# Deeper x tile ring (four to eight slots, half of them in the freed raw-weight buffers), with the sync queue and first-norm schedule rearranged around it

A Trainium2 kernel in raw Bass, reviewed for correctness before it was run.

## The reference

~~~python
import numpy as np
import jax
import jax.numpy as jnp
def _softmax(x, axis=-1):
    return jax.nn.softmax(x, axis=axis)
def _gelu(x):
    return jax.nn.gelu(x, approximate=True)
def _silu(x):
    return jax.nn.silu(x)
def _sigmoid(x):
    return jax.nn.sigmoid(x)
def _layernorm(x, axis=-1, eps=1e-05):
    m = jnp.mean(x, axis=axis, keepdims=True)
    v = jnp.var(x, axis=axis, keepdims=True)
    return (x - m) / jnp.sqrt(v + eps)
def _scatter_add(tgt, idx, src, axis=0):
    return tgt.at[idx].add(src)
def _segment_sum(src, seg, n):
    return jax.ops.segment_sum(src, seg, n)
kernel_name = 'mk_xattn_ffn_d1_seqx_r2_228e2e'
def setup_inputs(seed: int=0):
    np.random.seed(seed)
    _w = jnp.asarray
    def _rec_inputs():
        import jax
        import jax.numpy as jnp
        _rk = jax.random.key(seed)
        x = -0.000125 + 0.9999 * jax.random.normal(jax.random.fold_in(_rk, 1), (8, 1024, 1024), jnp.float32)
        _lenS = 1024 - jax.random.randint(jax.random.fold_in(_rk, 7), (8,), 0, max(1, 1024 // 4) + 1, jnp.int32)
        _lenS2 = 64 - jax.random.randint(jax.random.fold_in(_rk, 8), (8,), 0, max(1, 64 // 4) + 1, jnp.int32)
        _ctx_2048P = jax.random.normal(jax.random.fold_in(_rk, 11), (8, 16, 1024), jnp.float32)
        _ctx_2048c = jax.random.dirichlet(jax.random.fold_in(_rk, 511), 0.3 * jnp.ones((16,), jnp.float32), (8, 64))
        _ctx_2048t = jnp.einsum('bsk,bkd->bsd', _ctx_2048c, _ctx_2048P)
        _ctx_2048t = _ctx_2048t * jax.lax.rsqrt(jnp.mean(jnp.square(_ctx_2048t)) + 1e-12) * 0.953939
        ctx_2048 = -0.000514642 + 1.00011 * (_ctx_2048t + 0.3 * jax.random.normal(jax.random.fold_in(_rk, 611), (8, 64, 1024), jnp.float32))
        _validS = jnp.arange(1024)[None, :] < _lenS[:, None]
        _validS2 = jnp.arange(64)[None, :] < _lenS2[:, None]
        _causal = jnp.tril(jnp.ones((1024, 1024), dtype=bool))
        mask_BxS2_bk0 = jnp.logical_not(jnp.broadcast_to(_validS2[:, :], (8, 64)))
        return (x, ctx_2048, mask_BxS2_bk0)
    x, ctx_2048, mask_BxS2_bk0 = _rec_inputs()
    def _L0_xattn_setup():
        import jax, jax.numpy as jnp
        import numpy as np
        key = jax.random.key(seed)
        k1, k2, k3 = jax.random.split(key, 3)
        B, S, D, M = (8, 1024, 1024, 128)
        hidden_states = jax.random.normal(k1, (B, S, D), dtype=jnp.float32)
        memory_tokens = jax.random.normal(k2, (B, M, D), dtype=jnp.float32)
        memory_mask = jax.random.randint(k3, (B, M), 0, 2).astype(jnp.bool_)
        return {'hidden_states': hidden_states, 'memory_tokens': memory_tokens, 'memory_mask': memory_mask}
    _L0_xattn_all = _L0_xattn_setup()
    _L0_xattn_in = {k: v for k, v in _L0_xattn_all.items() if k in ()}
    del _L0_xattn_all
    def _L0_ffn_setup():
        import jax, jax.numpy as jnp
        import numpy as np
        NUM_EXPERTS = 8
        RANK = 16
        TOP_K = 2
        SCALING = 32.0 / RANK
        IN_F = 1024
        OUT_F = 1024
        key = jax.random.key(seed)
        k1, k2, k3, k4, k5 = jax.random.split(key, 5)
        B, T = (4, 1024)
        x = jax.random.normal(k1, (B, T, IN_F), dtype=jnp.float32)
        bound_w = 1.0 / np.sqrt(IN_F)
        weight = jax.random.uniform(k2, (OUT_F, IN_F), jnp.float32, -bound_w, bound_w)
        lora_A = jax.random.uniform(k3, (NUM_EXPERTS, RANK, IN_F), jnp.float32, -bound_w, bound_w)
        lora_B = 0.02 * jax.random.normal(k4, (NUM_EXPERTS, OUT_F, RANK), dtype=jnp.float32)
        router_w = jax.random.uniform(k5, (NUM_EXPERTS, IN_F), jnp.float32, -bound_w, bound_w)
        return {'x': x, 'weight': weight, 'lora_A': lora_A, 'lora_B': lora_B, 'router_w': router_w}
    _L0_ffn_all = _L0_ffn_setup()
    _L0_ffn_in = {k: v for k, v in _L0_ffn_all.items() if k in ('weight', 'lora_A', 'lora_B', 'router_w')}
    del _L0_ffn_all
    return {'x': x, 'ctx_2048': ctx_2048, 'mask_BxS2_bk0': mask_BxS2_bk0, 'L0_ffn_weight': _L0_ffn_in['weight'], 'L0_ffn_lora_A': _L0_ffn_in['lora_A'], 'L0_ffn_lora_B': _L0_ffn_in['lora_B'], 'L0_ffn_router_w': _L0_ffn_in['router_w']}
def reference(x, ctx_2048, mask_BxS2_bk0, L0_ffn_weight, L0_ffn_lora_A, L0_ffn_lora_B, L0_ffn_router_w):
    import jax
    import jax.numpy as jnp
    def _L0_xattn_ref(hidden_states, memory_tokens, memory_mask):
        import jax, jax.numpy as jnp
        import numpy as np
        B, S, D = hidden_states.shape
        scale = 1.0 / jnp.sqrt(jnp.asarray(D, hidden_states.dtype))
        scores = jnp.einsum('bsd,bmd->bsm', hidden_states, memory_tokens) * scale
        neg_inf = jnp.asarray(-1e+30, scores.dtype)
        scores = jnp.where(memory_mask[:, None, :], scores, neg_inf)
        attn = jax.nn.softmax(scores, axis=-1)
        readout = jnp.einsum('bsm,bmd->bsd', attn, memory_tokens)
        valid_b = jnp.any(memory_mask, axis=-1)
        out = jnp.where(valid_b[:, None, None], readout, jnp.zeros_like(readout))
        return out
    def _L0_ffn_ref(x, weight, lora_A, lora_B, router_w):
        import jax, jax.numpy as jnp
        import numpy as np
        NUM_EXPERTS = 8
        RANK = 16
        TOP_K = 2
        SCALING = 32.0 / RANK
        IN_F = 1024
        OUT_F = 1024
        B, T, D = x.shape
        N = B * T
        base = jnp.einsum('btd,od->bto', x, weight)
        logits = jnp.einsum('btd,ed->bte', x, router_w)
        probs = jax.nn.softmax(logits, axis=-1)
        topk_vals, topk_idx = jax.lax.top_k(probs, TOP_K)
        topk_vals = topk_vals / topk_vals.sum(axis=-1, keepdims=True)
        w_dense = jnp.zeros((N, NUM_EXPERTS), dtype=x.dtype).at[jnp.arange(N)[:, None], topk_idx.reshape(N, TOP_K)].set(topk_vals.reshape(N, TOP_K))
        x_flat = x.reshape(N, D)
        Ax = jnp.einsum('nd,erd->ner', x_flat, lora_A)
        expert_out = jnp.einsum('ner,ne,eor->no', Ax, w_dense, lora_B) * SCALING
        return base + expert_out.reshape(B, T, OUT_F)
    x = x + _L0_xattn_ref(_layernorm(x, axis=-1), ctx_2048, mask_BxS2_bk0)
    x = x + _L0_ffn_ref(_layernorm(x, axis=-1), L0_ffn_weight, L0_ffn_lora_A, L0_ffn_lora_B, L0_ffn_router_w)
    return x
_drawn_inputs = setup_inputs
def setup_inputs(seed=0):
    import zlib
    import numpy as np
    out = dict(_drawn_inputs(seed))
    spreads = {}
    factors = {}
    for name, (base, spread) in spreads.items():
        noise = np.random.default_rng([zlib.crc32(name.encode()), seed]).standard_normal(out[name].shape)
        drawn = base * np.exp(spread * noise) if base else spread * noise
        out[name] = jnp.asarray(drawn.astype(out[name].dtype))
    for name, factor in factors.items():
        out[name] = (out[name] * factor).astype(out[name].dtype)
    return out
~~~

## The kernel before

This version passed the check below.

Parts that the change does not touch are left out, as marked.

~~~python
import concourse.bass as bass
from concourse import mybir
from contextlib import ExitStack
def xattn_lora_moe_kernel(
    nc: bass.Bass,
    x_in: bass.AP,
    xT_in: bass.AP,
    ctx_in: bass.AP,
    ctxT_in: bass.AP,
    wT_in: bass.AP,
    bT_in: bass.AP,
    out: bass.AP,
):
    f32 = mybir.dt.float32
    f32r = mybir.dt.float32r
    u8 = mybir.dt.uint8
    u32 = mybir.dt.uint32
    ALU = mybir.AluOpType
    ACT = mybir.ActivationFunctionType
    AX = mybir.AxisListType
    P = 128
    NT, _, D = x_in.shape
    NB, _, _, M = ctxT_in.shape
    ER, O = bT_in.shape
    WC = wT_in.shape[2]
    LR = WC - O
    E = LR - ER
    R = ER // E
    C = D // P
    HC = C // 2
    H = 512
    TPB = NT // NB
    CW = ctx_in.shape[2]
    T2 = 2 * P
    XS = 4
    Q = 4
    QP = P // Q
    DQ = D // Q
    EQ = E // Q
    TS = 2
    QS = Q // TS
    EPS = 1e-5
    SCALING = 2.0
    SCALE = float(D) ** -0.5
    MASKED = 1e30
    assert D == 2 * H and O == 2 * H and M * 2 == P and ER == P and TPB % XS == 0
    SIDE = WC // 6 * 2
    W0 = O - 2 * SIDE
    GROUPS = [(0, W0 + LR), (W0 + LR, SIDE), (W0 + LR + SIDE, SIDE)]
    OUTS = [(0, W0), (W0, SIDE), (W0 + SIDE, SIDE)]
    G = len(GROUPS)
    WPARTS = 4
    CP = C // WPARTS
    LAST = (NB - 1, TPB - 1)
    def count(tile, per, more=0):
        b, j = tile
        return b * (TPB * per) + (j * per + more)
    def after(tile, n):
        return (tile[0], tile[1] + n)
    def exists(tile):
        return not isinstance(tile[0], int) or tile[0] * TPB + tile[1] < NT
    def slot(tile):
        return tile[1] % XS
    def pairs(tile, per, more=0):
        b, j = tile
        return b * (TPB // 2 * per) + (j // 2 * per + more)
    stack = ExitStack()
    with stack:
        def sb(name, shape, dt=f32):
            return stack.enter_context(nc.sbuf_tensor(name, shape, dt))
        def ps(name, shape):
            return stack.enter_context(nc.psum_tensor(name, shape, f32))
        def sem(name):
            return stack.enter_context(nc.semaphore(name))
# ... lines 75 to 77 left out
        b_lo = sb("b_lo", [P, O], f32r)
        w_raw = [sb(f"w_raw{i}", [P, C, GROUPS[0][1]]) for i in range(2)]
        b_raw = w_raw[1][:, 0:3, :].rearrange("p c n -> p (c n)")[:, 0:O]
        ctxT = sb("ctxT", [P, C, 2 * M], f32r)
        ctx_hi = sb("ctx_hi", [P, D], f32r)
# ... lines 83 to 85 left out
        ctxT_raw = sb("ctxT_raw", [P, C, M])
        ctxT_centred = sb("ctxT_centred", [P, C, M])
        ctx_sum = sb("ctx_sum", [P, M])
        mask_f = sb("mask_f", [P, M])
        mask_bias = sb("mask_bias", [P, M])
        any_valid = sb("any_valid", [P, 1])
        x = sb("x", [P, XS, D])
        xn = sb("xn", [P, D])
        xq = sb("xq", [P, Q, DQ])
        xT_raw = sb("xT_raw", [P, 2, 2, C, P])
        xT_hi = sb("xT_hi", [P, 2, C, P], f32r)
        xT_lo = sb("xT_lo", [P, 2, C, P], f32r)
        sT = sb("sT", [P, T2])
# ... lines 99 to 109 left out
        rstd1 = sb("rstd1", [P, 1])
        first_stats1 = sb("first_stats1", [P, 12])
        first_mean_var1 = sb("first_mean_var1", [P, 2])
        stats2 = sb("stats2", [P, 12])
        mean_var2 = sb("mean_var2", [P, 2])
        var_eps2 = sb("var_eps2", [P, 1])
        rstd2 = sb("rstd2", [P, 1])
        neg_mean2 = sb("neg_mean2", [P, 1])
        shift2 = sb("shift2", [P, 1])
        s_part = sb("s_part", [P, M])
        s_all = sb("s_all", [P, M])
# ... lines 121 to 132 left out
        gate_inv = sb("gate_inv", [P, 1])
        gate_b = sb("gate_b", [P, E])
        w_dense = sb("w_dense", [P, E])
        h = sb("h", [P, ER])
        hT_hi = sb("hT_hi", [P, P], f32r)
        hT_lo = sb("hT_lo", [P, P], f32r)
        hq = w_raw[0][:, C - 1, 0:P]
        eq = w_raw[0][:, C - 1, P:2 * P]
        e_raw = w_raw[0][:, C - 1, 2 * P:3 * P]
        sq = w_raw[0][:, C - 2, 0:T2]
        s_raw = w_raw[0][:, C - 3, 0:T2].rearrange("p (i k c) -> p i k c", i=Q, k=2)
        base_ps = [[ps(f"base_ps{g}_{k}", [P, H]) for k in range(2 if g == 0 else 1)] for g in range(G)]
        s_ps = ps("s_ps", [P, H])
        h_ps = ps("h_ps", [P, H])
        ro_ps = ps("ro_ps", [P, D])
        st_ps = ro_ps[:, 0:2 * M]
        et_ps = ro_ps[:, H:H + P]
        def base_bank(tile, g):
            return base_ps[g][tile[1] % len(base_ps[g])]
        def lr_ps(tile):
            return base_bank(tile, 0)[:, W0:W0 + LR]
        def first_x2T(tile, i):
            if tile == (0, 0):
                return base_bank(tile, 1 + i)[:, :]
            return base_bank(tile, 0)[:, :] if i == 0 else h_ps[:, :]
        def first_e(i):
            return e_split[:, :].rearrange("p (r j) -> p j r", j=Q)[:, 2 * i:2 * i + 2, :]
        def by_blocks(t):
            return t.rearrange("p (j r) -> p j r", r=QP)
        def half(t, i):
            return t[:, i * H:(i + 1) * H]
        def chunks(t, i):
            return t[:, i * HC:(i + 1) * HC, :].rearrange("p c n -> p (c n)")
        def w_columns(t, g):
            c0, n = GROUPS[g]
            return t[:, :, c0:c0 + n]
        def w_part(t, g, r):
            return w_columns(t, g)[:, r * CP:(r + 1) * CP, :]
        def raw_part(g, r):
            return w_raw[g % 2][:, r * CP:(r + 1) * CP, 0:GROUPS[g][1]]
        x_loaded = [sem(f"x_loaded{s}") for s in range(XS)]
        stored = [sem(f"stored{s}") for s in range(XS)]
        xT_loaded = [[sem(f"xT_loaded{k}_{i}") for i in range(2)] for k in range(2)]
        ctxT_loaded = sem("ctxT_loaded")
        ctxT_rest_loaded = sem("ctxT_rest_loaded")
        xT_rest_loaded = [sem(f"xT_rest_loaded{i}") for i in range(2)]
        x_rest_loaded = [sem(f"x_rest_loaded{i}") for i in range(2)]
        ctx_loaded = sem("ctx_loaded")
        ctx_rest_loaded = sem("ctx_rest_loaded")
# ... lines 182 to 185 left out
        CONSTANTS = E + 4
# ... lines 187 to 245 left out
        FREE = 2 * G
        out_done = sem("out_done")
        block = stack.enter_context(nc.Block())
        def w_low(engine, g, r):
            engine.wait_ge(w_hi_done[g], r + 1)
            engine.tensor_tensor(w_part(w_lo, g, r), raw_part(g, r), w_part(w_hi, g, r).bitcast(f32),
                                 ALU.subtract).then_inc(w_split[g][r], 1)
        def first_ctx_low(engine, i, done):
            engine.wait_ge(ctx_hi_done, 1)
            engine.tensor_tensor(half(ctx_lo, i), half(ctx_raw, i), half(ctx_hi, i).bitcast(f32),
                                 ALU.subtract).then_inc(done, 1)
        def e_exchange(engine, tile, i0):
            engine.wait_ge(eq_done, count(tile, 1, 1 - 4))
            for i in range(i0, i0 + 2):
                engine.dma_start(e_raw[:, i * QP:(i + 1) * QP], eq[i * QP:(i + 1) * QP, :]).then_inc(e_loaded, 16)
        def ctx_low(engine, b):
            engine.wait_ge(ctx_hi_done, b + 1)
            engine.tensor_tensor(ctx_lo[:, :], ctx_raw[:, 0:D], ctx_hi[:, :].bitcast(f32),
                                 ALU.subtract).then_inc(ctx_split, 1)
        @block.sync
        def _(sp):
            def load_x(tile):
                b, j = tile
                sp.dma_start(x[:, slot(tile), :], x_in[b * TPB + j]).then_inc(x_loaded[slot(tile)], 16)
            def load_xT(tile):
                b, j = tile
                k = j // 2 % 2
                for i in range(2):
                    sp.dma_start(xT_raw[:, k, i], xT_in[b * TPB + (j + i)]).then_inc(xT_loaded[k][i], 16)
            def load_ctx(b):
                sp.dma_start(ctx_raw[:, :], ctx_in[b]).then_inc(ctx_loaded, 16)
            def load_w(g, r):
                sp.dma_start(raw_part(g, r), w_part(wT_in, g, r)).then_inc(w_loaded[g][r], 16)
            def load_ctxT(b):
                sp.dma_start(ctxT_raw[:, :, :], ctxT_in[b]).then_inc(ctxT_loaded, 16)
            def store(tile):
                b, j = tile
                sp.wait_ge(out_done, count(tile, G, FREE + G))
                sp.dma_start(out[b * TPB + j], x[:, slot(tile), :]).then_inc(stored[slot(tile)], 16)
            def exchange(tile):
                sp.wait_ge(xn_done, count(tile, 1, 1))
                for a in range(Q):
                    sp.dma_start(xq[a * QP:(a + 1) * QP, :, :],
                                 xn[:, a * DQ:(a + 1) * DQ]).then_inc(xq_loaded, 16)
            sp.dma_start(ctxT_raw[:, 0:HC, :], ctxT_in[0][:, 0:HC, :]).then_inc(ctxT_loaded, 16)
            sp.dma_start(xT_raw[:, 0, 0, 0:HC, :], xT_in[0][:, 0:HC, :]).then_inc(xT_loaded[0][0], 16)
            sp.dma_start(x[:, 0, 0:H], x_in[0][:, 0:H]).then_inc(x_loaded[0], 16)
            sp.dma_start(ctx_raw[:, 0:H], ctx_in[0][:, 0:H]).then_inc(ctx_loaded, 16)
            sp.dma_start(xT_raw[:, 0, 1, 0:HC, :], xT_in[1][:, 0:HC, :]).then_inc(xT_loaded[0][1], 16)
            sp.dma_start(x[:, 1, 0:H], x_in[1][:, 0:H]).then_inc(x_loaded[1], 16)
            for g in range(2):
                for r in range(WPARTS):
                    load_w(g, r)
            load_xT((0, 2))
            for r in range(WPARTS):
                sp.wait_ge(w_split[0][r], 1)
                load_w(2, r)
            load_x((0, 2))
            load_x((0, 3))
            for r in range(WPARTS):
                sp.wait_ge(w_split[1][r], 1)
            sp.dma_start(b_raw, bT_in).then_inc(b_loaded, 16)
            load_xT((0, 4))
            def h_exchange(tile):
                sp.wait_ge(hq_done, count(tile, 1, 1 - 2))
                for i in range(Q):
                    sp.dma_start(h[:, i * QP:(i + 1) * QP], hq[i * QP:(i + 1) * QP, :]).then_inc(h_loaded, 16)
            def s_exchange(tile):
                sp.wait_ge(sq_done, pairs(tile, 1, 1 - 2))
                for i in range(Q):
                    sp.dma_start(s_raw[:, i].rearrange("p k c -> p (k c)"),
                                 sq[i * QP:(i + 1) * QP, :]).then_inc(s_loaded, 16)
            def step(tile, first=False):
                b, j = tile
                store(tile)
                if exists(after(tile, 2)) and not first:
                    exchange(after(tile, 2))
                if exists(after(tile, 3)) and not first:
                    e_exchange(sp, after(tile, 3), 2)
                if exists(after(tile, 1)) and not first:
                    h_exchange(after(tile, 1))
                if exists(after(tile, XS)):
                    sp.wait_ge(stored[slot(tile)], b * (16 * TPB // XS) + 16 * (j // XS + 1))
                    load_x(after(tile, XS))
                if first:
                    sp.wait_ge(xT_split, pairs((0, 2), 2, 2))
                    load_xT((0, 6))
                if j % 2 == 1 and exists(after(tile, 7)):
                    sp.wait_ge(xT_split, pairs(after(tile, 3), 2, 2))
                    load_xT(after(tile, 7))
                if j % 2 == 0 and exists(after(tile, 4)):
                    s_exchange(after(tile, 4))
                if j == 0 and exists((b, TPB)):
                    sp.wait_ge(ctx_split, b + 1)
                    sp.wait_ge(mask_step, b * 3 + 3)
                    load_ctx(b + 1)
                    sp.wait_ge(ctx_centred, b + 1)
                    load_ctxT(b + 1)
            for j in range(TPB):
                step((0, j), first=(j == 0))
            with sp.Fori(1, NB - 1) as b:
                for j in range(TPB):
                    step((b, j))
            for j in range(TPB - 1):
                step((NB - 1, j))
            for g in range(G):
                o0, n = OUTS[g]
                sp.wait_ge(out_done, count(LAST, G, FREE + g + 1))
                sp.dma_start(out[NT - 1][:, o0:o0 + n], x[:, slot(LAST), o0:o0 + n]).then_inc(stored[slot(LAST)], 16)
            for s in range(XS):
                sp.wait_ge(stored[s], 16 * NT // XS + (16 * (G - 1) if s == slot(LAST) else 0))
        @block.gpsimd
        def _(pool):
            pool.memset(one_dth[:, :], 1.0 / D).then_inc(constants_ready, 1)
            pool.memset(ident[:, :], 0.0).then_inc(ident_zeroed, 1)
# ... lines 361 to 367 left out
            pool.wait_ge(constants_ready, CONSTANTS)
            def norm1(tile):
                pool.wait_ge(ln1_step, count(tile, 2, 2))
                pool.tensor_tensor(var_eps1[:, :], sum_sq1[:, :], eps_sum[:, :], ALU.add).then_inc(var_eps1_done, 1)
                pool.wait_ge(var_eps1_done, count(tile, 1, 1))
                pool.tensor_tensor(rstd1[:, :], var_eps1[:, :], neg_half[:, :], ALU.pow).then_inc(rstd1_done, 1)
            def norm2(tile):
                pool.wait_ge(ln2_step, count(tile, 4, 4))
                pool.tensor_tensor(rstd2[:, :], var_eps2[:, :], neg_half[:, :], ALU.pow).then_inc(rstd2_done, 1)
                pool.wait_ge(neg_mean2_done, count(tile, 1, 1))
                pool.wait_ge(rstd2_done, count(tile, 1, 1))
                pool.tensor_tensor(shift2[:, :], neg_mean2[:, :], rstd2[:, :], ALU.mult).then_inc(shift2_done, 1)
            def step(tile):
                if exists(after(tile, 2)):
                    norm1(after(tile, 2))
                    norm2(after(tile, 2))
            norm1((0, 0))
            first_ctx_low(pool, 0, first_ctx_half)
            pool.wait_ge(xT_split, 2)
            w_low(pool, 0, 0)
            norm2((0, 0))
            norm1((0, 1))
            pool.wait_ge(x2T_hi_done, 1)
            w_low(pool, 0, 3)
            pool.wait_ge(w_split[1][3], 1)
            w_low(pool, 1, 2)
            norm2((0, 1))
            pool.wait_ge(h_done, 1)
            w_low(pool, 2, 0)
            norm1((0, 2))
            norm1((0, 3))
            norm2((0, 2))
            norm2((0, 3))
            for j in range(2, TPB):
                step((0, j))
            with pool.Fori(1, NB - 1) as b:
                for j in range(TPB):
                    step((b, j))
            for j in range(TPB):
                step((NB - 1, j))
        @block.scalar
        def _(act):
# ... lines 410 to 412 left out
            def ctx_high(b):
                act.wait_ge(ctx_loaded, b * 16 + 16)
                if isinstance(b, int) and b == 0:
                    act.wait_ge(ctx_rest_loaded, 16)
                act.wait_ge(readout_done, count((b, 0), 2))
                act.copy(ctx_hi[:, :], ctx_raw[:, 0:D]).then_inc(ctx_hi_done, 1)
            def norm1_mean(tile):
                b, j = tile
                xs = x[:, slot(tile), :]
                junk = x2T[:, :, :].rearrange("p c n -> p (c n)")
                act.wait_ge(x_loaded[slot(tile)], b * (16 * TPB // XS) + 16 * (j // XS + 1))
                if isinstance(b, int) and tile == (0, 0):
                    act.wait_ge(x_rest_loaded[0], 16)
                act.wait_ge(rstd1_done, count(tile, 1))
                if not isinstance(b, int) or b > 0 or j > 1:
                    act.wait_ge(x2T_split, count(tile, 2, -2))
                act.activation(junk, xs, ACT.Identity, scale=-1.0 / D, accum_out=neg_mean1[:, :]).then_inc(ln1_step, 1)
            def norm1_squares(tile):
                xs = x[:, slot(tile), :]
                junk = x2T[:, :, :].rearrange("p c n -> p (c n)")
                act.wait_ge(ln1_step, count(tile, 2, 1))
                act.activation(junk, xs, ACT.Square, bias=neg_mean1[:, :], accum_out=sum_sq1[:, :]).then_inc(ln1_step, 1)
            def xT_high(tile, i):
                b, j = tile
                k = j // 2 % 2
                act.wait_ge(xT_loaded[k][i], b * (16 * TPB // 4) + 16 * (j // 4 + 1))
                if isinstance(b, int) and tile == (0, 0):
                    act.wait_ge(xT_rest_loaded[i], 16)
                act.wait_ge(sT_done, pairs(tile, 1))
# ... lines 442 to 446 left out
            def softmax_exp(tile):
                act.wait_ge(softmax_step, count(tile, 5, 3))
                act.wait_ge(eq_done, count(tile, 1, -4))
                act.activation(e_all[:, :], s_all[:, :], ACT.Exp, bias=neg_max[:, :],
                               accum_out=e_sum[:, :]).then_inc(exp_done, 1)
                act.activation(e_split[:, 0:M], s_all[:, :], ACT.Exp, bias=neg_max[:, :]).then_inc(exp_done, 1)
            def eT_copy(tile):
                act.wait_ge(e_loaded, count(tile, 16 * Q, 16 * Q * (1 - 4)))
                act.wait_ge(readout_done, count(tile, 2))
                act.copy(eT[:, :], e_raw).then_inc(eT_copied, 1)
            def first_softmax_exp(tile):
# ... lines 458 to 460 left out
                act.wait_ge(eT_done, count(tile, 1))
                act.activation(e_all[:, :], s_all[:, :], ACT.Exp, bias=neg_max[:, :],
                               accum_out=e_sum[:, :]).then_inc(exp_done, 1)
                act.activation(first_e(0), by_blocks(s_all[:, :]), ACT.Exp, bias=neg_max[:, :]).then_inc(exp_done, 1)
            def first_eT_copy(tile):
                act.wait_ge(eT_done, count(tile, 1, 1))
                act.wait_ge(readout_done, count(tile, 2))
                act.copy(eT[:, :], et_ps).then_inc(eT_copied, 1)
            def norm2(tile):
                act.wait_ge(shift2_done, count(tile, 1, 1))
                act.wait_ge(x2T_done, count(tile, TS))
                act.activation(xn[:, :], x[:, slot(tile), :], ACT.Identity, bias=shift2[:, :],
                               scale=rstd2[:, :]).then_inc(xn_done, 1)
            def x2T_high(tile):
                act.wait_ge(x2T_done, count(tile, TS, TS))
                for i in range(2):
                    act.copy(chunks(xT2_hi[:, tile[1] % 2], i), chunks(x2T, i)).then_inc(x2T_hi_done, 1)
            def gate_exp(tile):
                act.wait_ge(router_step, count(tile, 7, 1))
                act.activation(gate_num[:, :], top8[:, 0:1], ACT.Exp, bias=top8[:, 1:2],
                               scale=-1.0).then_inc(gate_exp_done, 1)
            def hT_high(tile):
# ... lines 483 to 493 left out
                act.copy(sT[:, P:T2], s_ps[:, P:T2]).then_inc(sT_copied, 1)
            def first_norm2(tile):
                act.wait_ge(shift2_done, count(tile, 1, 1))
                act.wait_ge(x2T_done, count(tile, TS))
                for i, done in enumerate([first_xn_half, xn_done]):
                    act.activation(half(xn, i).rearrange("p (c a n) -> p a c n", a=Q, n=QP),
                                   x[:, slot(tile), :].rearrange("p (a c n) -> p a c n", a=Q, n=QP)[:, :, i * HC:(i + 1) * HC],
                                   ACT.Identity, bias=shift2[:, :], scale=rstd2[:, :]).then_inc(done, 1)
            def first_x2T_high(tile):
                for i in range(2):
                    act.wait_ge(x2T_done, count(tile, TS, i + 1))
                    act.copy(chunks(xT2_hi[:, tile[1] % 2], i), first_x2T(tile, i)).then_inc(x2T_hi_done, 1)
            def b_high():
                act.wait_ge(b_loaded, 16)
                act.copy(b_hi[:, :], b_raw).then_inc(b_hi_done, 1)
            def w_high(g, r):
                act.wait_ge(w_loaded[g][r], 16)
                act.copy(w_part(w_hi, g, r), raw_part(g, r)).then_inc(w_hi_done[g], 1)
            def step(tile):
                b, j = tile
                nxt, nxt2 = after(tile, 1), after(tile, 2)
                if exists(nxt2):
                    norm1_mean(nxt2)
                    norm1_squares(nxt2)
                if exists(nxt):
                    norm2(nxt)
                if exists(nxt2):
                    softmax_exp(nxt2)
                gate_exp(tile)
                if exists(nxt2):
                    e_exchange(act, nxt2, 0)
                if j == TPB - 2 and exists((b, TPB)):
                    ctx_high(b + 1)
                if j == TPB - 4 and exists((b, TPB)):
                    ctxT_high(b + 1)
                if exists(nxt2):
                    eT_copy(nxt2)
                hT_high(tile)
                if exists(nxt):
                    x2T_high(nxt)
                if j % 2 == 1 and exists(after(tile, 5)):
                    for i in range(2):
                        xT_high(after(tile, 5), i)
            act.dma_start(ctxT_raw[:, HC:C, :], ctxT_in[0][:, HC:C, :]).then_inc(ctxT_rest_loaded, 16)
            act.dma_start(xT_raw[:, 0, 0, HC:C, :], xT_in[0][:, HC:C, :]).then_inc(xT_rest_loaded[0], 16)
            act.dma_start(x[:, 0, H:D], x_in[0][:, H:D]).then_inc(x_rest_loaded[0], 16)
            act.dma_start(ctx_raw[:, H:CW], ctx_in[0][:, H:CW]).then_inc(ctx_rest_loaded, 16)
            act.dma_start(xT_raw[:, 0, 1, HC:C, :], xT_in[1][:, HC:C, :]).then_inc(xT_rest_loaded[1], 16)
            act.dma_start(x[:, 1, H:D], x_in[1][:, H:D]).then_inc(x_rest_loaded[1], 16)
            act.wait_ge(constants_ready, CONSTANTS)
            act.copy(gate_num[:, :], neg_half[:, :]).then_inc(tables_loaded, 1)
            xT_high((0, 0), 0)
            ctxT_high(0)
            norm1_mean((0, 0))
            norm1_squares((0, 0))
            first_sT_copy()
            ctx_high(0)
# ... lines 551 to 573 left out
            first_x2T_high((0, 1))
            norm1_mean((0, 2))
            norm1_squares((0, 2))
            sT_copy((0, 2))
            b_high()
            first_softmax_exp((0, 2))
            first_hT_high((0, 0))
            first_eT_copy((0, 2))
            norm1_mean((0, 3))
            norm1_squares((0, 3))
            for i in range(2):
                xT_high((0, 4), i)
            gate_exp((0, 1))
            first_norm2((0, 2))
            first_softmax_exp((0, 3))
            first_x2T_high((0, 2))
            first_hT_high((0, 1))
            first_eT_copy((0, 3))
            for i in range(2):
                xT_high((0, 6), i)
            for j in range(2, TPB):
                step((0, j))
            with act.Fori(1, NB - 1) as b:
                for j in range(TPB):
                    step((b, j))
            for j in range(TPB):
                step((NB - 1, j))
        @block.vector
        def _(dve):
            def mask(b):
                if b == 0:
                    dve.wait_ge(ctx_rest_loaded, 16)
                else:
                    dve.wait_ge(ctx_loaded, b * 16 + 16)
                dve.tensor_copy(mask_f[:, :], mask_raw).then_inc(mask_step, 1)
# ... lines 609 to 624 left out
                dve.wait_ge(ctxT_hi_done, b + 1)
                dve.tensor_tensor(ctxT[:, :, M:2 * M], ctxT_centred[:, :, :], ctxT[:, :, 0:M].bitcast(f32),
                                  ALU.subtract).then_inc(ctxT_split, 1)
            def first_norm1_stats():
                for i, loaded in enumerate([x_loaded[1], x_rest_loaded[1]]):
                    dve.wait_ge(loaded, 16)
                    dve.bn_stats(first_stats1[:, 6 * i:6 * i + 6], half(x[:, 1, :], i)).then_inc(first_ln1_step, 1)
                dve.wait_ge(first_ln1_step, 2)
                dve.sem_inc(waits_alone, 1)
                dve.bn_aggr(first_mean_var1[:, :], first_stats1[:, :]).then_inc(first_ln1_step, 1)
                dve.wait_ge(first_ln1_step, 3)
                dve.wait_ge(var_eps1_done, 1)
                dve.tensor_scalar(sum_sq1[:, :], first_mean_var1[:, 1:2], float(D), None, ALU.mult).then_inc(ln1_step, 2)
            def first_x2T_low(tile):
                for i in range(2):
                    dve.wait_ge(x2T_hi_done, count(tile, 2, i + 1))
                    dve.tensor_tensor(chunks(xT2_lo[:, tile[1] % 2], i), first_x2T(tile, i),
                                      chunks(xT2_hi[:, tile[1] % 2], i).bitcast(f32), ALU.subtract).then_inc(x2T_split, 1)
            def b_low():
                dve.wait_ge(b_hi_done, 1)
                dve.tensor_tensor(b_lo[:, :], b_raw, b_hi[:, :].bitcast(f32), ALU.subtract).then_inc(b_split, 1)
            def xT_low(tile, i):
                dve.wait_ge(xT_hi_done, pairs(tile, 2, i + 1))
                dve.tensor_tensor(xT_lo[:, i], xT_raw[:, tile[1] // 2 % 2, i], xT_hi[:, i].bitcast(f32),
                                  ALU.subtract).then_inc(xT_split, 1)
            def first_xT_low(t, i):
                if t == 0:
                    dve.wait_ge(xT_hi_done, 1)
                else:
                    dve.wait_ge(xT_hi_done, 2)
                dve.tensor_tensor(chunks(xT_lo[:, t], i), chunks(xT_raw[:, 0, t], i),
                                  chunks(xT_hi[:, t], i).bitcast(f32), ALU.subtract)\
                   .then_inc(first_xT_half if i == 0 else xT_split, 1)
            def softmax_scores(tile):
                b, j = tile
# ... lines 660 to 695 left out
            def s_transposes(tile):
                dve.wait_ge(sT_done, pairs(tile, 1, 1))
                dve.transpose(sq.rearrange("p (j k c) -> p k j c", k=2, c=QP),
                              s_ps[:, 0:T2].rearrange("p (k j c) -> p k j c", k=2, c=QP)).then_inc(sq_done, 1)
            def first_softmax_split(tile):
                dve.wait_ge(exp_done, count(tile, 2, 2))
# ... lines 702 to 705 left out
                dve.reciprocal(e_inv[:, :], e_sum[:, :]).then_inc(softmax_step, 1)
                dve.wait_ge(softmax_step, count(tile, 5, 4))
                dve.tensor_tensor(e_scale[:, :], e_inv[:, :], any_valid[:, :], ALU.mult).then_inc(softmax_step, 1)
            def add_readout(tile):
                dve.wait_ge(softmax_step, count(tile, 5, 5))
                for i in range(2):
                    xh = half(x[:, slot(tile), :], i)
                    dve.wait_ge(readout_done, count(tile, 2, i + 1))
                    dve.scalar_tensor_tensor(out=xh, in0=half(ro_ps, i), scalar=e_scale[:, :], in1=xh,
                                             op0=ALU.mult, op1=ALU.add).then_inc(x1_done, 1)
            def norm2_stats(tile):
                dve.wait_ge(x1_done, count(tile, 2, 2))
                for i in range(2):
                    dve.bn_stats(stats2[:, 6 * i:6 * i + 6], half(x[:, slot(tile), :], i)).then_inc(ln2_step, 1)
                dve.wait_ge(ln2_step, count(tile, 4, 2))
                dve.sem_inc(waits_alone, 1)
                dve.bn_aggr(mean_var2[:, :], stats2[:, :]).then_inc(ln2_step, 1)
                dve.wait_ge(ln2_step, count(tile, 4, 3))
                dve.tensor_scalar(var_eps2[:, :], mean_var2[:, 1:2], EPS, None, ALU.add).then_inc(ln2_step, 1)
                dve.tensor_scalar(neg_mean2[:, :], mean_var2[:, 0:1], -1.0, None, ALU.mult).then_inc(neg_mean2_done, 1)
            def x2_transposes(tile, i):
                dve.wait_ge(xq_loaded, count(tile, 16 * Q, -16 * Q * 2))
                out_ = x2T[:, :, :].rearrange("p c (n g) -> p g c n", g=Q)
                dve.transpose(out_[:, i * QS:(i + 1) * QS],
                              xq[:, i * QS:(i + 1) * QS, :].rearrange("p g (c n) -> p g c n", n=QP)).then_inc(x2T_done, 1)
            def x2T_low(tile):
                k = tile[1] % 2
                for i in range(2):
                    dve.wait_ge(x2T_hi_done, count(tile, 2, i + 1))
                    dve.tensor_tensor(chunks(xT2_lo[:, k], i), chunks(x2T, i), chunks(xT2_hi[:, k], i).bitcast(f32),
                                      ALU.subtract).then_inc(x2T_split, 1)
            def router_top(tile):
                logits = lr_ps(tile)[:, ER:LR]
# ... lines 739 to 746 left out
            def router_gate(tile, turned=False):
# ... lines 748 to 758 left out
                if turned:
                    for i in range(EQ):
                        dve.scalar_tensor_tensor(out=h[:, :].rearrange("p (i r j) -> p i j r", i=EQ, r=R)[:, i],
# ... lines 762 to 764 left out
                                                 .to_broadcast([P, Q, R]),
                                                 op0=ALU.mult, op1=ALU.mult).then_inc(h_half if i == 0 else h_done, 1)
                    return
                dve.scalar_tensor_tensor(out=h[:, :].rearrange("p (e r) -> p e r", r=R),
                                         in0=lr_ps(tile)[:, 0:ER].rearrange("p (e r) -> p e r", r=R),
# ... lines 770 to 779 left out
                                  ALU.subtract).then_inc(hT_split, 1)
            def h_transposes(tile):
                dve.wait_ge(h_done, count(tile, 1, 1))
                dve.transpose(hq, h[:, :]).then_inc(hq_done, 1)
            def add_base(tile, g):
                o0, n = OUTS[g]
                xg = x[:, slot(tile), o0:o0 + n]
                dve.wait_ge(base_done, count(tile, G, g + 1))
                dve.tensor_tensor(xg, base_bank(tile, g)[:, 0:n], xg, ALU.add).then_inc(out_done, 1)
            def step(tile):
                b, j = tile
                nxt, nxt2 = after(tile, 1), after(tile, 2)
                if exists(nxt2):
                    softmax_scores(nxt2)
                router_top(tile)
                if exists(nxt2):
                    softmax_split(nxt2)
                    e_transposes(nxt2)
                router_gate(tile)
                h_transposes(tile)
# ... lines 800 to 817 left out
                if exists(nxt):
                    x2T_low(nxt)
                if exists(nxt2):
                    add_readout(nxt2)
                    norm2_stats(nxt2)
                if j == TPB - 3 and exists((b, TPB)):
# ... lines 824 to 887 left out
        def _(pe):
# ... lines 889 to 895 left out
            def first_scores(i):
                pe.wait_ge(first_xT_half, i + 1)
                cols = s_ps[:, i * P:(i + 1) * P]
                for c in range(C):
# ... lines 900 to 902 left out
                    mm = pe.matmul(cols, ctxT[:, c, :], xT_lo[:, i, c, :], start=False, stop=(c == C - 1))
                mm.then_inc(first_sT_done if i == 0 else sT_done, 1)
            def pair_scores(tile):
                b, j = tile
# ... lines 907 to 931 left out
            def readout(tile):
# ... lines 933 to 937 left out
                for i in range(2):
                    if first:
                        pe.wait_ge(first_ctx_half if i == 0 else ctx_split, 1)
                    pe.matmul(half(ro_ps, i), eT[:, :], half(ctx_hi, i), start=True, stop=False)
                    pe.matmul(half(ro_ps, i), eT[:, :], half(ctx_lo, i), start=False, stop=True)\
                      .then_inc(readout_done, 1)
            def base(tile, g, chunks_):
# ... lines 945 to 948 left out
                for c in chunks_:
                    if g == 0 and c % HC == 0:
                        pe.wait_ge(x2T_split, count(tile, 2, c // HC + 1))
                    mm = three(ps_, xT2_hi[:, k, c, :], xT2_lo[:, k, c, :], w_columns(w_hi, g)[:, c, :],
                               w_columns(w_lo, g)[:, c, :], c == 0, g == 0 and c == C - 1)
                if g == 0 and c == C - 1:
                    mm.then_inc(lr_done, 1)
            def first_base(g, product, chunks_):
                ps_ = base_bank((0, 0), g)[:, 0:GROUPS[g][1]]
                for c in chunks_:
                    if product == 0 and c % CP == 0:
                        pe.wait_ge(w_hi_done[g], c // CP + 1)
                    if product == 2 and c % CP == 0:
                        pe.wait_ge(w_split[g][c // CP], 1)
                    if g == 0 and c % HC == 0 and product == 0:
                        pe.wait_ge(x2T_hi_done, c // HC + 1)
                    if g == 0 and c % HC == 0 and product == 1:
                        pe.wait_ge(x2T_split, c // HC + 1)
                    a = xT2_lo if product == 1 else xT2_hi
                    w = w_lo if product == 2 else w_hi
# ... lines 969 to 976 left out
            def lora_second(tile, g):
                o0, n = OUTS[g]
                if isinstance(tile[0], int) and tile == (0, 0):
                    pe.wait_ge(b_split, 1)
                pe.wait_ge(hT_split, count(tile, 1, 1))
                three(base_bank(tile, g)[:, 0:n], hT_hi[:, :], hT_lo[:, :], b_hi[:, o0:o0 + n], b_lo[:, o0:o0 + n],
# ... lines 983 to 1046 left out
            base((0, 1), 2, range(4))
            pe.wait_ge(x2T_split, count((0, 2), 2, 2))
            h_transpose((0, 1))
            base((0, 1), 2, range(4, 5))
# ... lines 1051 to 1071 left out
def kernel(x, ctx_2048, mask_BxS2_bk0, L0_ffn_weight, L0_ffn_lora_A, L0_ffn_lora_B, L0_ffn_router_w):
# ... lines 1073 to 1076 left out
    P = 128
# ... lines 1078 to 1092 left out
    B, S, D = x.shape
    E, R, _ = lora_a.shape
    O = weight.shape[0]
# ... lines 1096 to 1107 left out
    args = [nc.dram_tensor(f"in_{n}", a.shape, mb.dt.from_np(a.dtype), kind="ExternalInput").ap()
            for n, a in arrays.items()]
    out = nc.dram_tensor("out", (B * S // P, P, O), mb.dt.float32, kind="ExternalOutput").ap()
# ... lines 1111 to 1114 left out
~~~

## The change

The change doubles the ring of x tiles to eight slots without using more SBUF, by placing slots 4 to 7 in `w_raw` once the weights and LoRA-B have been split. A tile is then loaded five steps ahead, so its load no longer waits for the store of the current tile. The sync queue issues the exchanges before the store. The first layernorm's statistics are written one tile further ahead on ScalarE and GpSimd, with the scratch wait adjusted to match.

~~~diff
--- before.py
+++ after.py
@@ -31,9 +31,11 @@
     H = 512
     TPB = NT // NB
     CW = ctx_in.shape[2]
     T2 = 2 * P
-    XS = 4
+    XS = 8
+    XF = 4
+    XA = 5
     Q = 4
     QP = P // Q
     DQ = D // Q
     EQ = E // Q
@@ -88,9 +90,9 @@
         ctx_sum = sb("ctx_sum", [P, M])
         mask_f = sb("mask_f", [P, M])
         mask_bias = sb("mask_bias", [P, M])
         any_valid = sb("any_valid", [P, 1])
-        x = sb("x", [P, XS, D])
+        x_first = sb("x_first", [P, XF, D])
         xn = sb("xn", [P, D])
         xq = sb("xq", [P, Q, DQ])
         xT_raw = sb("xT_raw", [P, 2, 2, C, P])
         xT_hi = sb("xT_hi", [P, 2, C, P], f32r)
@@ -135,8 +137,10 @@
         w_dense = sb("w_dense", [P, E])
         h = sb("h", [P, ER])
         hT_hi = sb("hT_hi", [P, P], f32r)
         hT_lo = sb("hT_lo", [P, P], f32r)
+        x_rest = [w_raw[0], w_raw[1], w_raw[1], w_raw[1]]
+        x_from = [0, 0, D, 2 * D]
         hq = w_raw[0][:, C - 1, 0:P]
         eq = w_raw[0][:, C - 1, P:2 * P]
         e_raw = w_raw[0][:, C - 1, 2 * P:3 * P]
         sq = w_raw[0][:, C - 2, 0:T2]
@@ -146,8 +150,13 @@
         h_ps = ps("h_ps", [P, H])
         ro_ps = ps("ro_ps", [P, D])
         st_ps = ro_ps[:, 0:2 * M]
         et_ps = ro_ps[:, H:H + P]
+        def x(tile):
+            i = slot(tile) - XF
+            if i < 0:
+                return x_first[:, slot(tile), :]
+            return x_rest[i][:, :, :].rearrange("p c n -> p (c n)")[:, x_from[i]:x_from[i] + D]
         def base_bank(tile, g):
             return base_ps[g][tile[1] % len(base_ps[g])]
         def lr_ps(tile):
             return base_bank(tile, 0)[:, W0:W0 + LR]
@@ -265,9 +274,9 @@
         @block.sync
         def _(sp):
             def load_x(tile):
                 b, j = tile
-                sp.dma_start(x[:, slot(tile), :], x_in[b * TPB + j]).then_inc(x_loaded[slot(tile)], 16)
+                sp.dma_start(x(tile), x_in[b * TPB + j]).then_inc(x_loaded[slot(tile)], 16)
             def load_xT(tile):
                 b, j = tile
                 k = j // 2 % 2
                 for i in range(2):
@@ -280,20 +289,20 @@
                 sp.dma_start(ctxT_raw[:, :, :], ctxT_in[b]).then_inc(ctxT_loaded, 16)
             def store(tile):
                 b, j = tile
                 sp.wait_ge(out_done, count(tile, G, FREE + G))
-                sp.dma_start(out[b * TPB + j], x[:, slot(tile), :]).then_inc(stored[slot(tile)], 16)
+                sp.dma_start(out[b * TPB + j], x(tile)).then_inc(stored[slot(tile)], 16)
             def exchange(tile):
                 sp.wait_ge(xn_done, count(tile, 1, 1))
                 for a in range(Q):
                     sp.dma_start(xq[a * QP:(a + 1) * QP, :, :],
                                  xn[:, a * DQ:(a + 1) * DQ]).then_inc(xq_loaded, 16)
             sp.dma_start(ctxT_raw[:, 0:HC, :], ctxT_in[0][:, 0:HC, :]).then_inc(ctxT_loaded, 16)
             sp.dma_start(xT_raw[:, 0, 0, 0:HC, :], xT_in[0][:, 0:HC, :]).then_inc(xT_loaded[0][0], 16)
-            sp.dma_start(x[:, 0, 0:H], x_in[0][:, 0:H]).then_inc(x_loaded[0], 16)
+            sp.dma_start(x((0, 0))[:, 0:H], x_in[0][:, 0:H]).then_inc(x_loaded[0], 16)
             sp.dma_start(ctx_raw[:, 0:H], ctx_in[0][:, 0:H]).then_inc(ctx_loaded, 16)
             sp.dma_start(xT_raw[:, 0, 1, 0:HC, :], xT_in[1][:, 0:HC, :]).then_inc(xT_loaded[0][1], 16)
-            sp.dma_start(x[:, 1, 0:H], x_in[1][:, 0:H]).then_inc(x_loaded[1], 16)
+            sp.dma_start(x((0, 1))[:, 0:H], x_in[1][:, 0:H]).then_inc(x_loaded[1], 16)
             for g in range(2):
                 for r in range(WPARTS):
                     load_w(g, r)
             load_xT((0, 2))
@@ -305,8 +314,11 @@
             for r in range(WPARTS):
                 sp.wait_ge(w_split[1][r], 1)
             sp.dma_start(b_raw, bT_in).then_inc(b_loaded, 16)
             load_xT((0, 4))
+            for r in range(2):
+                sp.wait_ge(w_split[2][r], 1)
+            load_x((0, 4))
             def h_exchange(tile):
                 sp.wait_ge(hq_done, count(tile, 1, 1 - 2))
                 for i in range(Q):
                     sp.dma_start(h[:, i * QP:(i + 1) * QP], hq[i * QP:(i + 1) * QP, :]).then_inc(h_loaded, 16)
@@ -316,26 +328,31 @@
                     sp.dma_start(s_raw[:, i].rearrange("p k c -> p (k c)"),
                                  sq[i * QP:(i + 1) * QP, :]).then_inc(s_loaded, 16)
             def step(tile, first=False):
                 b, j = tile
-                store(tile)
                 if exists(after(tile, 2)) and not first:
                     exchange(after(tile, 2))
                 if exists(after(tile, 3)) and not first:
                     e_exchange(sp, after(tile, 3), 2)
                 if exists(after(tile, 1)) and not first:
                     h_exchange(after(tile, 1))
-                if exists(after(tile, XS)):
-                    sp.wait_ge(stored[slot(tile)], b * (16 * TPB // XS) + 16 * (j // XS + 1))
-                    load_x(after(tile, XS))
+                if j % 2 == 0 and exists(after(tile, 4)) and not first:
+                    s_exchange(after(tile, 4))
+                store(tile)
+                if exists(after(tile, XA)):
+                    bx, jx = after(tile, XA)
+                    if not isinstance(b, int) or b > 0 or jx >= XS:
+                        sp.wait_ge(stored[jx % XS], b * (16 * TPB // XS) + 16 * (jx // XS))
+                    elif jx == XF + 1:
+                        sp.wait_ge(b_split, 1)
+                    load_x(after(tile, XA))
                 if first:
                     sp.wait_ge(xT_split, pairs((0, 2), 2, 2))
                     load_xT((0, 6))
+                    s_exchange(after(tile, 4))
                 if j % 2 == 1 and exists(after(tile, 7)):
                     sp.wait_ge(xT_split, pairs(after(tile, 3), 2, 2))
                     load_xT(after(tile, 7))
-                if j % 2 == 0 and exists(after(tile, 4)):
-                    s_exchange(after(tile, 4))
                 if j == 0 and exists((b, TPB)):
                     sp.wait_ge(ctx_split, b + 1)
                     sp.wait_ge(mask_step, b * 3 + 3)
                     load_ctx(b + 1)
@@ -350,9 +367,9 @@
                 step((NB - 1, j))
             for g in range(G):
                 o0, n = OUTS[g]
                 sp.wait_ge(out_done, count(LAST, G, FREE + g + 1))
-                sp.dma_start(out[NT - 1][:, o0:o0 + n], x[:, slot(LAST), o0:o0 + n]).then_inc(stored[slot(LAST)], 16)
+                sp.dma_start(out[NT - 1][:, o0:o0 + n], x(LAST)[:, o0:o0 + n]).then_inc(stored[slot(LAST)], 16)
             for s in range(XS):
                 sp.wait_ge(stored[s], 16 * NT // XS + (16 * (G - 1) if s == slot(LAST) else 0))
         @block.gpsimd
         def _(pool):
@@ -377,10 +394,11 @@
                 pool.wait_ge(neg_mean2_done, count(tile, 1, 1))
                 pool.wait_ge(rstd2_done, count(tile, 1, 1))
                 pool.tensor_tensor(shift2[:, :], neg_mean2[:, :], rstd2[:, :], ALU.mult).then_inc(shift2_done, 1)
             def step(tile):
+                if exists(after(tile, 3)):
+                    norm1(after(tile, 3))
                 if exists(after(tile, 2)):
-                    norm1(after(tile, 2))
                     norm2(after(tile, 2))
             norm1((0, 0))
             first_ctx_low(pool, 0, first_ctx_half)
             pool.wait_ge(xT_split, 2)
@@ -397,8 +415,9 @@
             norm1((0, 2))
             norm1((0, 3))
             norm2((0, 2))
             norm2((0, 3))
+            norm1((0, 4))
             for j in range(2, TPB):
                 step((0, j))
             with pool.Fori(1, NB - 1) as b:
                 for j in range(TPB):
@@ -417,19 +436,19 @@
                 act.wait_ge(readout_done, count((b, 0), 2))
                 act.copy(ctx_hi[:, :], ctx_raw[:, 0:D]).then_inc(ctx_hi_done, 1)
             def norm1_mean(tile):
                 b, j = tile
-                xs = x[:, slot(tile), :]
+                xs = x(tile)
                 junk = x2T[:, :, :].rearrange("p c n -> p (c n)")
                 act.wait_ge(x_loaded[slot(tile)], b * (16 * TPB // XS) + 16 * (j // XS + 1))
                 if isinstance(b, int) and tile == (0, 0):
                     act.wait_ge(x_rest_loaded[0], 16)
                 act.wait_ge(rstd1_done, count(tile, 1))
                 if not isinstance(b, int) or b > 0 or j > 1:
-                    act.wait_ge(x2T_split, count(tile, 2, -2))
+                    act.wait_ge(x2T_split, count(tile, 2, -2 if isinstance(b, int) and b == 0 and j < XF else -4))
                 act.activation(junk, xs, ACT.Identity, scale=-1.0 / D, accum_out=neg_mean1[:, :]).then_inc(ln1_step, 1)
             def norm1_squares(tile):
-                xs = x[:, slot(tile), :]
+                xs = x(tile)
                 junk = x2T[:, :, :].rearrange("p c n -> p (c n)")
                 act.wait_ge(ln1_step, count(tile, 2, 1))
                 act.activation(junk, xs, ACT.Square, bias=neg_mean1[:, :], accum_out=sum_sq1[:, :]).then_inc(ln1_step, 1)
             def xT_high(tile, i):
@@ -468,9 +487,9 @@
                 act.copy(eT[:, :], et_ps).then_inc(eT_copied, 1)
             def norm2(tile):
                 act.wait_ge(shift2_done, count(tile, 1, 1))
                 act.wait_ge(x2T_done, count(tile, TS))
-                act.activation(xn[:, :], x[:, slot(tile), :], ACT.Identity, bias=shift2[:, :],
+                act.activation(xn[:, :], x(tile), ACT.Identity, bias=shift2[:, :],
                                scale=rstd2[:, :]).then_inc(xn_done, 1)
             def x2T_high(tile):
                 act.wait_ge(x2T_done, count(tile, TS, TS))
                 for i in range(2):
@@ -496,9 +515,9 @@
                 act.wait_ge(shift2_done, count(tile, 1, 1))
                 act.wait_ge(x2T_done, count(tile, TS))
                 for i, done in enumerate([first_xn_half, xn_done]):
                     act.activation(half(xn, i).rearrange("p (c a n) -> p a c n", a=Q, n=QP),
-                                   x[:, slot(tile), :].rearrange("p (a c n) -> p a c n", a=Q, n=QP)[:, :, i * HC:(i + 1) * HC],
+                                   x(tile).rearrange("p (a c n) -> p a c n", a=Q, n=QP)[:, :, i * HC:(i + 1) * HC],
                                    ACT.Identity, bias=shift2[:, :], scale=rstd2[:, :]).then_inc(done, 1)
             def first_x2T_high(tile):
                 for i in range(2):
                     act.wait_ge(x2T_done, count(tile, TS, i + 1))
@@ -511,11 +530,8 @@
                 act.copy(w_part(w_hi, g, r), raw_part(g, r)).then_inc(w_hi_done[g], 1)
             def step(tile):
                 b, j = tile
                 nxt, nxt2 = after(tile, 1), after(tile, 2)
-                if exists(nxt2):
-                    norm1_mean(nxt2)
-                    norm1_squares(nxt2)
                 if exists(nxt):
                     norm2(nxt)
                 if exists(nxt2):
                     softmax_exp(nxt2)
@@ -533,14 +549,17 @@
                     x2T_high(nxt)
                 if j % 2 == 1 and exists(after(tile, 5)):
                     for i in range(2):
                         xT_high(after(tile, 5), i)
+                if exists(after(tile, 3)):
+                    norm1_mean(after(tile, 3))
+                    norm1_squares(after(tile, 3))
             act.dma_start(ctxT_raw[:, HC:C, :], ctxT_in[0][:, HC:C, :]).then_inc(ctxT_rest_loaded, 16)
             act.dma_start(xT_raw[:, 0, 0, HC:C, :], xT_in[0][:, HC:C, :]).then_inc(xT_rest_loaded[0], 16)
-            act.dma_start(x[:, 0, H:D], x_in[0][:, H:D]).then_inc(x_rest_loaded[0], 16)
+            act.dma_start(x((0, 0))[:, H:D], x_in[0][:, H:D]).then_inc(x_rest_loaded[0], 16)
             act.dma_start(ctx_raw[:, H:CW], ctx_in[0][:, H:CW]).then_inc(ctx_rest_loaded, 16)
             act.dma_start(xT_raw[:, 0, 1, HC:C, :], xT_in[1][:, HC:C, :]).then_inc(xT_rest_loaded[1], 16)
-            act.dma_start(x[:, 1, H:D], x_in[1][:, H:D]).then_inc(x_rest_loaded[1], 16)
+            act.dma_start(x((0, 1))[:, H:D], x_in[1][:, H:D]).then_inc(x_rest_loaded[1], 16)
             act.wait_ge(constants_ready, CONSTANTS)
             act.copy(gate_num[:, :], neg_half[:, :]).then_inc(tables_loaded, 1)
             xT_high((0, 0), 0)
             ctxT_high(0)
@@ -590,8 +609,10 @@
             first_hT_high((0, 1))
             first_eT_copy((0, 3))
             for i in range(2):
                 xT_high((0, 6), i)
+            norm1_mean((0, 4))
+            norm1_squares((0, 4))
             for j in range(2, TPB):
                 step((0, j))
             with act.Fori(1, NB - 1) as b:
                 for j in range(TPB):
@@ -627,9 +648,9 @@
                                   ALU.subtract).then_inc(ctxT_split, 1)
             def first_norm1_stats():
                 for i, loaded in enumerate([x_loaded[1], x_rest_loaded[1]]):
                     dve.wait_ge(loaded, 16)
-                    dve.bn_stats(first_stats1[:, 6 * i:6 * i + 6], half(x[:, 1, :], i)).then_inc(first_ln1_step, 1)
+                    dve.bn_stats(first_stats1[:, 6 * i:6 * i + 6], half(x((0, 1)), i)).then_inc(first_ln1_step, 1)
                 dve.wait_ge(first_ln1_step, 2)
                 dve.sem_inc(waits_alone, 1)
                 dve.bn_aggr(first_mean_var1[:, :], first_stats1[:, :]).then_inc(first_ln1_step, 1)
                 dve.wait_ge(first_ln1_step, 3)
@@ -708,16 +729,16 @@
                 dve.tensor_tensor(e_scale[:, :], e_inv[:, :], any_valid[:, :], ALU.mult).then_inc(softmax_step, 1)
             def add_readout(tile):
                 dve.wait_ge(softmax_step, count(tile, 5, 5))
                 for i in range(2):
-                    xh = half(x[:, slot(tile), :], i)
+                    xh = half(x(tile), i)
                     dve.wait_ge(readout_done, count(tile, 2, i + 1))
                     dve.scalar_tensor_tensor(out=xh, in0=half(ro_ps, i), scalar=e_scale[:, :], in1=xh,
                                              op0=ALU.mult, op1=ALU.add).then_inc(x1_done, 1)
             def norm2_stats(tile):
                 dve.wait_ge(x1_done, count(tile, 2, 2))
                 for i in range(2):
-                    dve.bn_stats(stats2[:, 6 * i:6 * i + 6], half(x[:, slot(tile), :], i)).then_inc(ln2_step, 1)
+                    dve.bn_stats(stats2[:, 6 * i:6 * i + 6], half(x(tile), i)).then_inc(ln2_step, 1)
                 dve.wait_ge(ln2_step, count(tile, 4, 2))
                 dve.sem_inc(waits_alone, 1)
                 dve.bn_aggr(mean_var2[:, :], stats2[:, :]).then_inc(ln2_step, 1)
                 dve.wait_ge(ln2_step, count(tile, 4, 3))
@@ -782,9 +803,9 @@
                 dve.wait_ge(h_done, count(tile, 1, 1))
                 dve.transpose(hq, h[:, :]).then_inc(hq_done, 1)
             def add_base(tile, g):
                 o0, n = OUTS[g]
-                xg = x[:, slot(tile), o0:o0 + n]
+                xg = x(tile)[:, o0:o0 + n]
                 dve.wait_ge(base_done, count(tile, G, g + 1))
                 dve.tensor_tensor(xg, base_bank(tile, g)[:, 0:n], xg, ALU.add).then_inc(out_done, 1)
             def step(tile):
                 b, j = tile
~~~

## The check

The check is the build for the chip, then a run in the instruction-level simulator with its race detector on. The run must end, and the outputs must be finite and agree with the reference within bounds. The ways it can end:

A. it passes
B. a data race: two accesses to the same memory (SBUF, PSUM or DRAM) that nothing orders, a PSUM bank conflict among them
C. a semaphore race: a wait that different increments can meet, or an increment or clear that is not ordered with a wait and can change what the wait sees
D. deadlock or hang: instructions wait on each other for ever, whether the build finds the cycle, the simulator stops, or the run times out
E. NaN or inf turns up in an output or on the way
F. wrong values: finite, but they differ from the reference by more than the check allows
G. a read of memory that was never written or still holds another tile's data, or an access out of bounds
H. the build refuses the kernel: no space, an operand or instruction that the hardware rules do not allow, or a check of the builder such as low-precision accumulation
I. the chip stops the program with an error

## The review, before the run

Numbers used: NT=64, NB=8, TPB=8, G=3, and groups 388, 386 and 386 wide. `w_raw[i]` holds 8*388 = 3104 floats per partition.

**Slot aliasing.** Slot 4 is `w_raw[0]` flat 0..1024, which lies in parts 0 and 1. `sp.wait_ge(w_split[2][r], 1)` for r = 0, 1 precedes `load_x((0, 4))`, and `w_low` runs only after `w_hi_done`, so both readers are finished. `s_raw`, `sq`, `hq`, `eq` and `e_raw` start at flat 1940 or later, so they are clear of it. Slots 5 to 7 are `w_raw[1]` 0..3072. All `w_split[1][r]` are awaited before the `b_raw` load. Slot 5, which is `b_raw`, waits for `b_split`. Safe.

**Ring counts.** Each slot gets one load and one store per batch. Loading (b,5) in step (b,0) waits `stored[5] >= 16b`, which is the store of (b-1,5). Loading (b,8) in step (b,3) waits `16b+16`, which is the store of (b,0). Slot 7 ends at 7*16 + 3*16 = 160 = 128 + 32, and the other slots end at 128. Safe.

**Sync order.** In step t, the exchanges for t+2, t+3 and t+1 and the scores exchange for t+4 need work from about step t+1. None of that work needs x(t+5) or the store of t. The new waits before step (0,0) are prerequisites of the `out_done` that the store already awaited. No cycle is visible.

**GpSimd order.** `norm1(t+3)` now precedes `norm2(t+2)`. Overwriting `rstd1` is still safe if, as its name suggests, `softmax_scores(t+2)` reads it before softmax step 3. ScalarE's `softmax_exp(t+2)` waits for that step and precedes `norm1_mean(t+3)`, whose `ln1_step` GpSimd awaits. The `norm2(t+2)` inputs do not depend on GpSimd having gone further.

**The `x2T` scratch.** `norm1_mean` and `norm1_squares` dump their elementwise output into `junk = x2T[...]`. The same buffer is written by `x2_transposes`, read by `x2T_high` on ScalarE and read by `x2T_low` on VectorE.

Moving the norm from the start of step t+1 to the end of step t leaves ScalarE's instruction order unchanged: `x2T_high(t+1)`, a possible `xT_high`, `norm1_mean(t+3)`, then `norm2(t+2)`. The required wait is therefore also unchanged. The last tile put in `x2T` before `norm1_mean(u)` is u-2, and its `x2T_low` brings `x2T_split` to 2(u-1) = 2u-2. The new line asks only for `-4`, which is tile u-3.

First case with real numbers: the end of step (0,2) runs `norm1_mean((0, 5))`.
- It waits `x2T_split >= 10-4 = 6`, which tiles 0 to 2 already satisfy.
- Tile 3 is the first to use the SBUF `x2T`. ScalarE has just run `x2T_high((0, 3))`.
- VectorE's `x2T_low((0, 3))` reads `chunks(x2T, i)` and brings the count to 7 and 8.

The other waits do not close this:
- `x_loaded[5]` depends on the store of tile 0 and on `b_split`.
- - `rstd1_done >= 5` is tile 4's rstd, which GpSimd issues without waiting for `x2T_low((0, 3))`.
- j=2 is even, so no `xT_high` intervenes.

The ScalarE write of `x2T` and the VectorE read of it are unordered. In time they likely sit back to back, because the second `x2T_hi_done` releases the VectorE read of the second half, and the write is ScalarE's next instruction after the copy that raises it. The same happens on every later tile whose norm runs there. `norm1_mean((0, 4))` with threshold 4 is harmless, since tile 2 came through PSUM.

The opposite direction is closed. `x2_transposes(t+2)` follows `xq_loaded`, which follows `xn_done`, which comes after the junk writes on ScalarE.

**Other checks.** The kernel takes eight more semaphores, within the 256 on the core, of which some are reserved. SBUF size is unchanged. The flat rearrange matches the form `b_raw` already used. The arithmetic is unchanged. If the race were not reported, corrupted `xT2_lo` would be the next symptom.

Least trusted place: `-2 if ... j < XF else -4` in `norm1_mean`.

Chances: A 6%, B 84%, C 2%, D 3%, E 0.5%, F 2%, G 1%, H 1%, I 0.5%.

Forecast: B

## The result

The version failed with a data race.

~~~text
RaceCondition: Single-core race (core 0)
WRITE(x2T) without proper synchronization with prior op READ(x2T) which is Activation instruction #78, but this WRITE is only synchronized with Activation instructions through #73.
Prior Instruction I-1193 : ACT TensorCopy wait:S[x2T_done]>=8 out=[dt.float32r@xT2_hi_set+1024:[[2048, 128], [1, 512]]] in=[dt.float32@x2T_set:[[1024, 128], [1, 512]]]  update:S[x2T_hi_done]++1
Current Instruction I-1198 : ACT Activation wait:S[x2T_split]>=6 out=[dt.float32@x2T_set:[[1024, 128], [1, 1024]], dt.float32@neg_mean1_set:[[1, 128], [1, 1]]] in=[dt.float32@w_raw1_set:[[3104, 128], [1, 1024]], 0, -0.0009765625, 0] func=ActivationFunctionType.Identity  update:S[ln1_step]++1
~~~

## The repair

A later version passed the same check. Against the failing version:

~~~diff
--- before.py
+++ after.py
@@ -438,19 +438,19 @@
             def norm1_mean(tile):
                 b, j = tile
                 xs = x(tile)
                 junk = x2T[:, :, :].rearrange("p c n -> p (c n)")
                 act.wait_ge(x_loaded[slot(tile)], b * (16 * TPB // XS) + 16 * (j // XS + 1))
                 if isinstance(b, int) and tile == (0, 0):
                     act.wait_ge(x_rest_loaded[0], 16)
                 act.wait_ge(rstd1_done, count(tile, 1))
                 if not isinstance(b, int) or b > 0 or j > 1:
-                    act.wait_ge(x2T_split, count(tile, 2, -2 if isinstance(b, int) and b == 0 and j < XF else -4))
+                    act.wait_ge(x2T_split, count(tile, 2, -2))
                 act.activation(junk, xs, ACT.Identity, scale=-1.0 / D, accum_out=neg_mean1[:, :]).then_inc(ln1_step, 1)
             def norm1_squares(tile):
                 xs = x(tile)
                 junk = x2T[:, :, :].rearrange("p c n -> p (c n)")
                 act.wait_ge(ln1_step, count(tile, 2, 1))
                 act.activation(junk, xs, ACT.Square, bias=neg_mean1[:, :], accum_out=sum_sq1[:, :]).then_inc(ln1_step, 1)
             def xT_high(tile, i):
                 b, j = tile
                 k = j // 2 % 2
~~~

## Why

The fault is the threshold of one wait in `norm1_mean`:

`act.wait_ge(x2T_split, count(tile, 2, -2 if isinstance(b, int) and b == 0 and j < XF else -4))`

The line guards the next activation, which writes its elementwise output into `junk`, a flat view of all of `x2T`. Before the change the offset was `-2` for every tile that waits there; tiles (0, 0) and (0, 1) skip the wait.

**Which instructions the tool names.** The current instruction waits `S[x2T_split]>=6` and reads `w_raw1_set` from its start. That start is slot 5, because `x_rest[1]` is `w_raw[1]` and `x_from[1]` is 0. The wait for tile (0, 5) is 2*5 - 4 = 6, so this is `norm1_mean((0, 5))`, which ScalarE issues at the end of `step((0, 2))`.

The prior instruction waits `S[x2T_done]>=8`, which is `count(tile, TS, TS)` = 3*2 + 2 for tile (0, 3). It writes `xT2_hi_set+1024`, which is buffer 1, first half. So it is the first copy of `x2T_high((0, 3))`, which reads `x2T` a few instructions earlier in the same step.

**Why nothing orders them.**
- Each tile raises `x2T_split` by 2, once per half, in `x2T_low` or in `first_x2T_low`. Six increments therefore cover tiles 0 to 2 only.
- Tile 3's `x2T_low` brings the count to 7 and 8, and its two halves wait on `x2T_hi_done` reaching 7 and 8. Those are the two copies of `x2T_high((0, 3))`. A wait for 8 would thus order the write after both ScalarE copies and both VectorE reads. A wait for 6 orders it after none of them.
- The other waits do not help. `rstd1_done >= 5` stands for tile 4's norm. `x_loaded[5]` stands for a load issued in the sync queue's step (0, 0).

In this report the detector did not accept program order on one engine as ordering. It says the write is synchronised "only ... through #73" while the read is #78. The printed code does not show which instruction #73 is.

**Why `-4` does not fit the move.** The norm now runs one tile further ahead, but from the end of step t instead of the start of step t+1. On ScalarE the preceding user of `x2T` is still `x2T_high` of tile u-2 when the norm of tile u starts. The required count is still 2(u-1) = 2u - 2.

**The repair.** It restores `count(tile, 2, -2)` for every tile that waits there, and this is its only changed line. Tile (0, 5) then waits for 8. This is a cure: the wait now covers the ScalarE reads and, directly, the VectorE reads in `x2T_low`.

The eight-slot ring, the sync queue's new order and the earlier `norm1` are left unchanged by the repair, and the repaired version passed with them, so none of them needed undoing.

**Not settled.** The tool reported only the first ScalarE read. The second copy and the two `x2T_low((0, 3))` reads are left unordered by the same arithmetic, but no message shows them. Later tiles use the same `-4`; whether each would be reported was not run.

## On a chip

Probably yes, though it was not run: ScalarE could overwrite `x2T` with the junk output while VectorE's `x2T_low` still reads it, which would put wrong values into `xT2_lo`. This rests on the code and on the Trainium skill's architecture overview, which calls unsynchronised access to one memory by two engines a real hazard. For the pair of ScalarE instructions that the tool named, nothing shown establishes harm on a chip.

## The review in hindsight

The review was right. The deciding step was the count: "its `x2T_low` brings `x2T_split` to 2(u-1) = 2u-2. The new line asks only for `-4`, which is tile u-3." It also picked the tile that the tool later named, "`x2T_split >= 10-4 = 6`", and it saw that moving the norm left ScalarE's instruction order unchanged.

One flaw is real. The review named only "The ScalarE write of `x2T` and the VectorE read of it" as unordered, and mentioned "ScalarE has just run `x2T_high((0, 3))`" without asking what orders that read before the write. The tool reported exactly this ScalarE pair. The code showed it: the old wait ordered ScalarE's own copies through VectorE, because `x2T_low` waits on `x2T_hi_done`. Lowering the threshold removed both orderings at once.

## What to carry to other kernels

When a stage is moved in an engine's program and a wait threshold is changed with it, recompute the threshold from the last users of the guarded buffer, on every engine that touches it, in the new order, not from how many tiles ahead the stage now runs. Include scratch outputs in this, since an unwanted elementwise result still writes its whole buffer. A wait on another engine's semaphore may also be the only thing that orders an engine against its own earlier reads; the race detector here did not accept program order in its place.
